# A change to a kernel

A Trainium2 kernel in raw Bass. Each change is traced through the code before it is run; then its result is given, and at the end why.

## The inputs

From the reference program:

~~~python
kernel_name = 'mk_adaln_d1_jaxref_r8_f5c877'
~~~

The reference program's inputs, by name, type and shape:

~~~text
L0_attn_x: float32 [8, 256, 128]
L0_attn_Wq: float32 [16, 128, 64]
L0_attn_Wk: float32 [16, 128, 64]
L0_attn_Wv: float32 [16, 128, 64]
L0_attn_Wp: float32 [1024, 128]
L0_attn_bp: float32 [128]
L0_attn_rel_table: float32 [33, 16]
L0_ffn_Wr: float32 [128, 8]
L0_ffn_br: float32 [8]
L0_ffn_W1: float32 [8, 128, 512]
L0_ffn_b1: float32 [8, 512]
L0_ffn_W2: float32 [8, 512, 128]
L0_ffn_b2: float32 [8, 128]
L0_ffn_gamma: float32 [128]
L0_ffn_beta: float32 [128]
L0_ffn_token_mask: int32 [4, 256]
L0_c: float32 [8, 128]
L0_wmod: float32 [128, 768]
~~~

## The kernel

This version passes the check below. Parts that the changes do not touch are left out, as marked.

~~~python
import concourse.bass as bass
from concourse import mybir
from contextlib import ExitStack
def adaln_attention_moe_kernel(nc, x, Wq, Wk, Wv, Wp, bp, rel_table, Wr, br, W1, b1, W2, b2,
                               gamma, beta, c, wmod, out):
    f32 = mybir.dt.float32
    f32r = mybir.dt.float32r
    bf16 = mybir.dt.bfloat16
    i32 = mybir.dt.int32
    ALU = mybir.AluOpType
    ACT = mybir.ActivationFunctionType
    X = mybir.AxisListType.X
    B, T, C = x.shape
    H, _, D = Wq.shape
    E, _, F = W1.shape
    P = 128
    REL = 16
    NT = B * T // P
    TPB = T // P
    assert (T, C, D, H, TPB) == (256, P, 64, 16, 2)
    CAP = -(-B * T * 5 // (4 * E))
    SLOTS = E * CAP
    TRASH = SLOTS
    HG = 4
    NHG = H // HG
    GROUPS = B * NHG
    UNROLL = 2 * NHG
    FT = F // P
    EPS = 1e-5
    NEG = -1e30
    SCALE = float(D) ** -0.5
    BAND = P + T - 1
    BITS = 30
    ROUNDS = BITS // 2
    MODS = 6
    SA, CA, GA, SB, CB, GB = range(MODS)
    ctx = ExitStack()
    with ctx:
        def sb(name, shape, dt=f32, within=ctx):
            return within.enter_context(nc.sbuf_tensor(name, shape, dt))
        def sem(name):
            return ctx.enter_context(nc.semaphore(name))
        mod_dram = nc.dram_tensor("mod_dram", [B, MODS * C], f32, kind="Internal").ap()
        band_dram = nc.dram_tensor("band_dram", [H, BAND], f32, kind="Internal").ap()
        xe_dram = nc.dram_tensor("xe_dram", [SLOTS, C], f32, kind="Internal").ap()
        ye_dram = nc.dram_tensor("ye_dram", [SLOTS + 1, C], f32, kind="Internal").ap()
        ident = sb("ident", [P, P])
        xr = sb("xr", [P, NT, C])
# ... lines 49 to 59 left out
        rstd = sb("rstd", [P, NT])
        rstd_all = sb("rstd_all", [P, NT])
        NEWTON = 3
        LN2_POOL_LINKS = 2
        nwt = sb("nwt", [P, 3, NT])
# ... lines 65 to 82 left out
        HI, LO = 0, 1
        attn = ExitStack()
        A_r = sb("A_r", [P, 2, H, C], f32r, attn)
        G_r = sb("G_r", [P, 2, H, C], f32r, attn)
# ... lines 87 to 94 left out
        stats2 = sb("stats2", [P, TPB, 6], f32, attn)
        mv2 = sb("mv2", [P, TPB, 2], f32, attn)
        nw2 = sb("nw2", [P, 4, TPB], f32, attn)
        gtmp = sb("gtmp", [P, 2, TPB, C], f32, attn)
        h_cur = sb("h_cur", [P, TPB, C], f32, attn)
        hTk = sb("hTk", [P, 2, 2, T], f32r, attn)
        start = ExitStack()
        wqkv = sb("wqkv", [P, 3, H, D], f32, start)
        wqT = sb("wqT", [P, H // 2, C], f32, start)
        wkT = sb("wkT", [P, H // 2, C], f32, start)
        wmod_sb = sb("wmod_sb", [P, MODS * C], f32, start)
        modrow = sb("modrow", [B, MODS, C], f32, start)
        wvT = sb("wvT", [P, H // 2, C], f32, start)
        wp_sb = sb("wp_sb", [P, H // 2, C], f32, start)
        start.close()
        h_r = sb("h_r", [P, 2, 2, TPB, C], f32r, attn)
        hTq = sb("hTq", [P, 2, 2, T], f32r, attn)
        kT = sb("kT", [P, 2, 2, HG, T], f32r, attn)
        pT0 = sb("pT0", [P, 2, 2, HG, T], f32r, attn)
        pT1 = sb("pT1", [P, 2, 2, HG, P], f32r, attn)
        uT = sb("uT", [P, 2, 2, HG, T], f32r, attn)
        band = sb("band", [H, BAND], f32, attn)
        tabT = sb("tabT", [H, 2 * REL + 1], f32, attn)
        cT = sb("cT", [P, B], f32, attn)
        silu = sb("silu", [P, 3, B], f32, attn)
        gsign = sb("gsign", [B, 2, C], f32, attn)
        attn.close()
        w1_sb = sb("w1_sb", [P, E, F])
        w2_sb = sb("w2_sb", [P, E, FT, C])
# ... lines 124 to 128 left out
        banks = ctx.enter_context(nc.psum_tensor("banks", [P, 8, 512], f32))
        KU, SP_, TP, OB, AUX, HT0 = (0, 1), (2, 3), (4, 5), 6, 7, 2
        ld_x0 = sem("ld_x0")
        ld_x, ld_w, ld_wp, ld_c, ld_mod, ld_tab, ld_small, ld_bias, st_band = (
            sem(n) for n in ("ld_x", "ld_w", "ld_wp", "ld_c", "ld_mod", "ld_tab", "ld_small",
                             "ld_bias", "st_band"))
        ld_w1, ld_w2 = sem("ld_w1"), sem("ld_w2")
        zero_set, zero_st = sem("zero_set"), sem("zero_st")
        id_set, id_made, band_made = sem("id_set"), sem("id_made"), sem("band_made")
        const_made = sem("const_made")
        silu_exp, silu_made = sem("silu_exp"), sem("silu_made")
        mod_ready, modrow_made, st_mod, ld_mod0, ld_modr = (
            sem(n) for n in ("mod_ready", "modrow_made", "st_mod", "ld_mod0", "ld_modr"))
        wt_ready, wt_high, wt_copied = sem("wt_ready"), sem("wt_high"), sem("wt_copied")
        stats_made, hn_chain = sem("stats_made"), sem("hn_chain")
        hr_high, hr_low, hTk_high, hTq_made = sem("hr_high"), sem("hr_low"), sem("hTk_high"), sem("hTq_made")
        k_high, t_high, u_high = sem("k_high"), sem("t_high"), sem("u_high")
# ... lines 146 to 174 left out
        def both(ap):
            return ap.unsqueeze(1).to_broadcast([P, TPB, C])
        LAG_S, LAG_T, LAG_U, LAG_O = 2, 3, 4, 5
        G_IN_STEP = ((10, 11), (12, 13))
        STEPS = GROUPS + 2 * NHG + 1
        def flip(ap):
            return ap.rearrange("p (t n) -> p t n", n=P)[:, :, ::-1]
        def heads_of(q):
            return slice(q % 2 + 8 * (q // 2 % 2), q % 2 + 8 * (q // 2 % 2) + 7, 2)
        class Links:
            def __init__(self, eng, chain, base=0, alone=False):
                self.eng, self.chain, self.count, self.alone = eng, chain, base, alone
            def __call__(self, ins):
                self.count = self.count + 1
                ins.then_inc(self.chain, 1)
                self.eng.wait_ge(self.chain, reached(self.eng, self.count) if self.alone else self.count)
        def rsqrt_steps(linked, scalar_op, tensor_op, y, a, var, out_):
            for k in range(NEWTON):
                linked(tensor_op(a, y, y, op=ALU.mult))
                linked(tensor_op(a, a, var, op=ALU.mult))
                linked(scalar_op(a, a, -0.5, 1.5, op0=ALU.mult, op1=ALU.add))
                linked(tensor_op(out_ if k == NEWTON - 1 else y, a, y, op=ALU.mult))
        wait_register = {}
        def reached(eng, value):
            if not isinstance(value, int):
                if eng not in wait_register:
                    wait_register[eng] = eng.alloc_register("reached")
                eng.reg_mov(wait_register[eng], value)
                value = wait_register[eng]
            eng.wait_ge(id_made, 1)
            return value
        def pT_part(r, a, k):
            part = pT1[:, r, a, :, :] if k == 2 else pT0[:, r, a, 2 * k:2 * k + 2, :]
            return part.rearrange("p h t -> p (h t)")
        def w_at(at):
            return at // NHG
        def has(at, lag):
            return 0 <= at - lag < GROUPS
        def attention(eng, step):
            for m in range(UNROLL):
                step(m, m, m // NHG)
            with eng.Fori(1, GROUPS // UNROLL) as i:
                for j in range(UNROLL):
                    step(UNROLL * i + j, UNROLL + j, 2 * i + j // NHG)
            for m in range(GROUPS, STEPS):
                step(m, m, m // NHG)
        @block.sync
        def _(sp):
            sp.dma_start(cT[:, :], c.rearrange("b k -> k b"), allow_slow_non_contiguous=True).then_inc(ld_c, 16)
            sp.dma_start(wmod_sb[:, :], wmod).then_inc(ld_mod, 16)
            sp.dma_start(wqkv[:, 0, :, :], Wq.rearrange("h c d -> c h d")).then_inc(ld_w, 16)
            sp.dma_start(wqkv[:, 1, :, :], Wk.rearrange("h c d -> c h d")).then_inc(ld_w, 16)
            x_tiles = x.rearrange("b (t p) n -> p (b t) n", p=P)
            sp.dma_start(xr[:, TPB:, :], x_tiles[:, TPB:, :]).then_inc(ld_x, 16)
            sp.dma_start(wqkv[:, 2, :, :], Wv.rearrange("h c d -> c h d")).then_inc(ld_wp, 16)
            sp.dma_start(wp_sb[:, :, :], Wp.rearrange("(g p) n -> p g n", p=P)).then_inc(ld_wp, 16)
            sp.wait_ge(modrow_made, 1)
            sp.dma_start(mod_dram, modrow[:, :, :].rearrange("b a n -> b (a n)")).then_inc(st_mod, 16)
            sp.wait_ge(st_mod, 16)
            sp.dma_start(mod[:, 0:2, :, :].rearrange("p b a n -> p b (a n)"), mod_dram[0:2, :].partition_broadcast(P)
                         ).then_inc(ld_mod0, 16)
            sp.wait_ge(band_made, 1)
            sp.dma_start(band_dram, band[:, :]).then_inc(st_band, 16)
            sp.wait_ge(st_band, 16)
            sp.dma_start(bias_sb[:, :, :], bass.AP(band_dram.tensor, 0, [[1, P], [BAND, H], [1, T]])
                         ).then_inc(ld_bias, 16)
            sp.dma_start(mod[:, 2:, :, :].rearrange("p b a n -> p b (a n)"), mod_dram[2:, :].partition_broadcast(P)
                         ).then_inc(ld_modr, 16)
            for dst, src in ((gamma_bc, gamma), (beta_bc, beta), (br_bc, br)):
                sp.dma_start(dst[:, :], src.partition_broadcast(P)).then_inc(ld_small, 16)
            sp.dma_start(b2_bc[:, :, :], b2.partition_broadcast(P)).then_inc(ld_small, 16)
            sp.dma_start(wr_sb[:, :], Wr).then_inc(ld_small, 16)
            sp.dma_start(b1_sb[:, :, :], b1.rearrange("e (f p) -> p e f", p=P), allow_slow_non_contiguous=True).then_inc(ld_small, 16)
            sp.wait_ge(zero_set, 1)
            for q in range(4):
                sp.dma_start(xe_dram.rearrange("(p a) n -> p (a n)", p=P)[:, 640 * q:640 * q + 640], zeros[:, :]
                             ).then_inc(zero_st, 16)
            sp.dma_start(ye_dram[TRASH:TRASH + 1, :], zeros[0:1, 0:C]).then_inc(zero_st, 16)
            sp.wait_ge(lg_copied, B + 1)
            sp.dma_start(w1_sb[:, :, :], W1.rearrange("e c f -> c e f")).then_inc(ld_w1, 16)
            sp.dma_start(w2_sb[:, :, :, :], W2.rearrange("e (f p) c -> p e f c", p=P)).then_inc(ld_w2, 16)
            sp.wait_ge(scattered, 2 * NT * 16)
            for q in range(E // 2):
                sp.dma_start(xe_sb[:, q, :, :],
                             xe_dram[q * 5 * P:(q + 1) * 5 * P, :].rearrange("(t p) n -> p t n", p=P)
                             ).then_inc(ld_xe[q], 16)
            for e in range(E):
                sp.wait_ge(y_copied, 2 * e + 2)
                sp.dma_start(ye_dram[e * CAP:e * CAP + 2 * P, :].rearrange("(t p) n -> p t n", p=P),
                             y_sb[:, e % 2, 0:2, :]).then_inc(st_y[e % 2], 16)
                sp.dma_start(ye_dram[e * CAP + 2 * P:(e + 1) * CAP, :],
                             y_sb[0:CAP - 2 * P, e % 2, 2, :]).then_inc(st_y[e % 2], 16)
            for s in range(4):
                sp.wait_ge(out_made, s + 1)
                sp.dma_start(out.rearrange("b (t p) n -> p (b t) n", p=P)[:, 4 * s:4 * s + 4, :],
                             y_got[1][:, 4 * s:4 * s + 4, :]).then_inc(st_out, 16)
            sp.wait_ge(st_out, 64)
# ... lines 272 to 296 left out
                def each(ap):
                    return ap[:, 2 * b:2 * b + TPB].unsqueeze(2).to_broadcast([P, TPB, C])
# ... lines 299 to 302 left out
            def step(m, at, w):
                if at == 0:
                    pool.wait_ge(stats_made, 1)
                    pool.wait_ge(ld_mod0, 16)
                if at == 1:
                    pool.wait_ge(ld_modr, 16)
                b = w - 2
                late = w_at(at) >= 2
                links = Links(pool, ln2_pool, LN2_POOL_LINKS * b, alone=True)
                def mods(k):
                    return mod[:, bass.ds(b, 1), k, :].to_broadcast([P, TPB, C])
                if at % NHG == 2 and late:
                    xb = xr[:, bass.ds(2 * b, TPB), :]
                    pool.wait_ge(attn_made, reached(pool, b + 1))
                    links(t_(gtmp[:, 1, :, :], gtmp[:, 0, :, :], mods(GA), op=ALU.mult))
                    t_(xb, xb, gtmp[:, 1, :, :], op=ALU.add).then_inc(x2_made, 1)
                if has(at, LAG_S):
                    n, r = m - LAG_S, at % 2
                    for k, (lo, hi) in enumerate(((0, P), (P, P + T))):
                        pool.wait_ge(inv_made, reached(pool, 2 * n + k + 1))
                        part = S2[:, r, :, lo:hi]
                        t_(part, part, rowinv[:, r, HG * k:HG * k + HG].unsqueeze(2)
                           .to_broadcast([P, HG, hi - lo]), op=ALU.mult).then_inc(normed, 1)
                if at % NHG == 0 and has(at, 0):
                    pool.wait_ge(hT_copied, reached(pool, w + 1))
                    if w_at(at) >= 2:
                        pool.wait_ge(s_ready, reached(pool, 3 * (m - 5) + 3))
                    for k in (HI, LO):
                        nc.gpsimd.tensor_copy(hTq[:, w_at(at) % 2, k, :].rearrange("p (t n) -> p t n", n=P),
                                              flip(hTk[:, w_at(at) % 2, k, :].bitcast(f32))).then_inc(hTq_made, 1)
                if at < B - 1:
                    input_of(at + 1)
                if at == B - 1:
                    nc.gpsimd.memset(hn[:, NT:, :], 0.0).then_inc(hn_chain, 4)
                if at % NHG == 3 and late:
                    links.count = LN2_POOL_LINKS * b + 1
                    pool.wait_ge(h2T_ready, reached(pool, w - 1))
                    pool.wait_ge(norm2_made, reached(pool, b + 1))
                    links(t_(gtmp[:, 1, :, :], gtmp[:, 0, :, :], mods(CB), op=ALU.mult))
                    t_(h2_cur[:, :, :], gtmp[:, 1, :, :], mods(SB), op=ALU.add).then_inc(h2_made, 1)
                    pool.wait_ge(h2_made, reached(pool, b + 2))
                    nc.gpsimd.tensor_copy(hn[:, bass.ds(2 * b, TPB), :], h2_cur[:, :, :]).then_inc(h2_kept, 1)
# ... lines 345 to 363 left out
        def _(act):
            act.dma_start(xr[:, 0:TPB, :], x[0].rearrange("(t p) n -> p t n", p=P)).then_inc(ld_x0, 16)
            act.dma_start(tabT[:, :], rel_table.rearrange("r h -> h r"), allow_slow_non_contiguous=True).then_inc(ld_tab, 16)
            act.dma_start(bp_bc[:, :], bp.partition_broadcast(P)).then_inc(ld_tab, 16)
            act.wait_ge(ld_c, 16)
            nc.scalar.activation(silu[:, 0, :], cT[:, :], ACT.Exp, scale=-1.0).then_inc(silu_exp, 1)
            def weights_out(q):
                act.wait_ge(wt_ready, q + 1)
                src = banks[:, 4 + q % 4, :]
                if q < 6:
                    dst = (wqT, wkT, wvT)[q // 2][:, 4 * (q % 2):4 * (q % 2) + 4, :].rearrange("p g n -> p (g n)")
                    nc.scalar.activation(dst, src, ACT.Copy).then_inc(wt_copied, 1)
                else:
                    dst = (A_r, G_r)[(q - 6) // 4][:, HI, heads_of(q - 6), :]
                    nc.scalar.activation(dst, src.rearrange("p (g n) -> p g n", g=4), ACT.Copy,
                                         scale=SCALE if q < 10 else 1.0).then_inc(wt_high, 1)
            for q in range(10):
                weights_out(q)
            def step(m, at, w):
                def exps(ks):
                    if not has(at, LAG_S):
                        return
                    n, r = m - LAG_S, at % 2
                    for k in ks:
                        h = k % HG
                        part = S2[:, r, h, P:P + T] if k // HG else S2[:, r, h, 0:P]
                        act.wait_ge(biased, 2 * HG * n + k + 1)
                        nc.scalar.activation(part, part, ACT.Exp, scale=-1.0,
                                             bias=rowmin[:, r, k:k + 1],
                                             accum_out=rowsum[:, r, k:k + 1]).then_inc(expd, 1)
                def t_part(k):
                    if not has(at, LAG_T):
                        return
                    n, r = m - LAG_T, (at - LAG_T) % 2
                    act.wait_ge(t_ready, 3 * n + k + 1)
                    if at - LAG_T >= 2:
                        act.wait_ge(u_ready, 2 * (m - 5) + 2)
                    nc.scalar.activation(pT_part(r, HI, k), banks[:, TP[(3 * (at - LAG_T) + k) % 2], :],
                                         ACT.Copy).then_inc(t_high, 1)
                def u_part(k):
                    if not has(at, LAG_U):
                        return
                    n = m - LAG_U
                    act.wait_ge(u_ready, 2 * n + k + 1)
                    if at - LAG_U >= 2:
                        act.wait_ge(o_ready, m - 5)
                    nc.scalar.activation(uT[:, at % 2, HI, 2 * k:2 * k + 2, :].rearrange("p h t -> p (h t)"),
                                         banks[:, KU[k], :], ACT.Copy).then_inc(u_high, 1)
                exps((0, 1, 2, 3))
                u_part(0)
                exps((4, 5))
                t_part(0)
                u_part(1)
                exps((6, 7))
                t_part(1)
                t_part(2)
                if has(at, 0):
                    for k in range(2):
                        act.wait_ge(k_ready, 2 * m + k + 1)
                        if at >= 2:
                            act.wait_ge(s_ready, 3 * (m - 2) + 3)
                        nc.scalar.activation(
                            kT[:, at % 2, HI, 2 * k:2 * k + 2, :].rearrange("p h t -> p (h t)"),
                            banks[:, KU[k], :], ACT.Copy).then_inc(k_high, 1)
                if at < 2:
                    for q in G_IN_STEP[at]:
                        weights_out(q)
                if at % NHG == 0 and 2 <= w_at(at) < B + 2:
                    act.wait_ge(o_ready, m - 4)
                    nc.scalar.activation(oT[:, :].rearrange("p (t n) -> p t n", n=P),
                                         flip(banks[:, OB, 0:T]), ACT.Copy).then_inc(oT_copied, 1)
            attention(act, step)
            act.wait_ge(top_made, 1)
# ... lines 437 to 445 left out
        def _(pe):
            mm, tr = nc.tensor.matmul, nc.tensor.transpose
            pe.wait_ge(const_made, 8)
            pe.wait_ge(id_made, 1)
            def weights(q):
                for g in range(4):
                    out_ = banks[:, 4 + q % 4, g * P:(g + 1) * P]
                    if q < 6:
                        gg = 4 * (q % 2) + g
                        last = tr(out_, wqkv[:, q // 2, 2 * gg:2 * gg + 2, :].rearrange("p h d -> p (h d)"),
                                  ident[:, :])
                        continue
                    h = range(H)[heads_of(q - 6)][g]
                    lo = D * (h % 2)
                    if q < 10:
                        l, r = wkT[lo:lo + D, h // 2, :], wqT[lo:lo + D, h // 2, :]
                    else:
                        l, r = wvT[lo:lo + D, h // 2, :], wp_sb[lo:lo + D, h // 2, :]
                    last = mm(out_, l, r, start=True, stop=True)
                last.then_inc(wt_ready, 1)
            pe.wait_ge(silu_made, 1)
            pe.wait_ge(ld_mod, 16)
            for k, (lo, hi) in enumerate(((0, 512), (512, MODS * C))):
                mm(banks[0:B, k, 0:hi - lo], silu[:, 1, :], wmod_sb[:, lo:hi],
                   start=True, stop=True).then_inc(mod_ready, 1)
            pe.wait_ge(ld_w, 32)
            for q in (0, 1, 2, 3):
                weights(q)
            pe.wait_ge(ld_wp, 32)
            for q in range(4, 10):
                pe.wait_ge(wt_copied, max(q - 3, 6 if q >= 6 else 0))
                weights(q)
            pe.wait_ge(hcur_made, 1)
            for t in range(TPB):
                last = tr(banks[:, HT0, t * P:(t + 1) * P], h_cur[:, t, :], ident[:, :])
            last.then_inc(hT_ready, 1)
            def mm3(out_, l, r, start, stop):
                mm(out_, l(HI), r(HI), start=start, stop=False)
                mm(out_, l(HI), r(LO), start=False, stop=False)
                return mm(out_, l(LO), r(HI), start=False, stop=stop)
            def step(m, at, w):
# ... lines 487 to 501 left out
                def transposed(k):
                    if not has(at, LAG_T):
                        return
                    n, r = m - LAG_T, (at - LAG_T) % 2
                    if k == 0:
                        pe.wait_ge(normed, 2 * n + 2)
                    if at - LAG_T > 0 or k == 2:
                        pe.wait_ge(t_copied, 3 * n + k - 1)
                    for q in range(4):
                        if k < 2:
# ... lines 512 to 557 left out
                if has(at, LAG_O):
                    n, r, g = m - LAG_O, (at - LAG_O) % 2, (at - LAG_O) % NHG
                    if at == LAG_O:
                        pe.wait_ge(wt_copied, 14)
                    pe.wait_ge(u_copied, 2 * n + 2)
                    if g == 0 and w_at(at) >= 2:
                        pe.wait_ge(oT_copied, w - 1)
# ... lines 565 to 577 left out
                if has(at, 0):
                    if at % NHG == 0:
                        pe.wait_ge(hT_copied, w + 1)
                    if at == 0:
                        pe.wait_ge(wt_copied, 10)
                    for k in range(2):
                        if has(at, LAG_U):
                            pe.wait_ge(u_copied, 2 * (m - LAG_U) + k + 1)
# ... lines 586 to 589 left out
                                       lambda a: A_r[:, a, HG * (at % NHG) + 2 * k + j, :],
                                       lambda a: hTk[:, w_at(at) % 2, a, :], True, True)
                        last.then_inc(k_ready, 1)
                if at < 2:
                    for q in G_IN_STEP[at]:
                        pe.wait_ge(wt_copied, q - 3)
                        weights(q)
                if at % NHG == 0 and w_at(at) >= 2:
                    pe.wait_ge(h2T_copied, w - 1)
# ... lines 599 to 607 left out
            def prefix(bank, mask):
                out_ = banks[:, bank, 0:NT * E].rearrange("p (t e) -> p t e", e=E)
                last = mm(out_, before_bf[:, :], mask, start=True, stop=False)
                for t in range(NT - 1):
                    last = mm(out_[:, t + 1:, :], ones_bf[:, :],
                              mask[:, t:t + 1, :].to_broadcast([P, NT - 1 - t, E]),
                              start=False, stop=t == NT - 2)
                return last
# ... lines 616 to 621 left out
            def expert_in(q):
                pe.wait_ge(ld_xe[q], 16)
                for k in range(2):
                    if q >= 1:
                        pe.wait_ge(x_copied, 2 * (q - 1) + k + 1)
                    for t in range(4 * k, min(4 * k + 4, 5)):
                        last = tr(banks[:, k, (t % 4) * P:(t % 4 + 1) * P], xe_sb[:, q, t, :], ident[:, :])
                    last.then_inc(x_ready, 1)
# ... lines 630 to 659 left out
        def _(dve):
            v = nc.vector
            link = Links(dve, dve_chain)
            def rsqrt(linked, out_, var, n):
                y, a = nwt[:, 1, 0:n], nwt[:, 2, 0:n]
                linked(v.tensor_scalar(nwt[:, 0, 0:n], var, EPS, None, op0=ALU.add))
                linked(v.tensor_scalar(a.bitcast(i32), nwt[:, 0, 0:n].bitcast(i32), 1, None,
                                       op0=ALU.logical_shift_right))
                linked(v.tensor_scalar(y.bitcast(i32), a.bitcast(i32), -1.0, float(0x5f3759df),
                                       op0=ALU.mult, op1=ALU.add))
                rsqrt_steps(linked, v.tensor_scalar, v.tensor_tensor, y, a, nwt[:, 0, 0:n], out_)
            dve.wait_ge(silu_exp, 1)
            link(v.tensor_scalar(silu[:, 1, :], silu[:, 0, :], 1.0, None, op0=ALU.add))
            link(v.reciprocal(silu[:, 2, :], silu[:, 1, :]))
# ... lines 674 to 690 left out
            def statistics(lo, hi, out_):
                for t in range(lo, hi):
                    last = v.bn_stats(stats[:, t, :], xr[:, t, :])
                link(last)
                for t in range(lo, hi):
                    last = v.bn_aggr(mv[:, t, :], stats[:, t, :])
                link(last)
                rsqrt(link, out_, mv[:, lo:hi, 1], hi - lo)
            dve.wait_ge(ld_x0, 16)
            statistics(0, TPB, rstd_all[:, 0:TPB])
            def weight_low(q):
                dve.wait_ge(wt_high, q - 5)
                half = (A_r, G_r)[(q - 6) // 4]
                v.scalar_tensor_tensor(half[:, LO, heads_of(q - 6), :],
                                       banks[:, 4 + q % 4, :].rearrange("p (g n) -> p g n", g=4),
                                       SCALE if q < 10 else 1.0,
                                       half[:, HI, heads_of(q - 6), :].bitcast(f32),
                                       op0=ALU.mult, op1=ALU.subtract).then_inc(wt_copied, 1)
            dve.wait_ge(ld_mod0, 16)
            for t in range(TPB):
                last = v.tensor_scalar(hn[:, t, :], xr[:, t, :], mv[:, t, 0:1], rstd_all[:, t:t + 1],
                                       op0=ALU.subtract, op1=ALU.mult)
            link(last)
            link(v.tensor_tensor(hn[:, 0:TPB, :], hn[:, 0:TPB, :], both(mod[:, 0, CA, :]), op=ALU.mult))
            v.tensor_tensor(h_cur[:, :, :], hn[:, 0:TPB, :], both(mod[:, 0, SA, :]), op=ALU.add
                            ).then_inc(hcur_made, 1)
            dve.wait_ge(ld_x, 16)
            statistics(TPB, NT, rstd_all[:, TPB:])
            v.tensor_copy(rstd[:, TPB:], rstd_all[:, TPB:]).then_inc(stats_made, 1)
            for q in range(6, 10):
                weight_low(q)
            dve.wait_ge(hT_ready, 1)
            v.tensor_copy(hTk[:, 0, HI, :], banks[:, HT0, 0:T]).then_inc(hTk_high, 1)
            dve.wait_ge(hTk_high, 1)
            v.tensor_tensor(hTk[:, 0, LO, :], banks[:, HT0, 0:T], hTk[:, 0, HI, :].bitcast(f32),
                            op=ALU.subtract).then_inc(hT_copied, 1)
            def ln2_ops(b):
                mean, var, a, z = mv2[:, :, 0], nw2[:, 3, :], nw2[:, 2, :], nw2[:, 1, :]
                stt = v.scalar_tensor_tensor
                yield lambda: [v.bn_stats(stats2[:, t, :], xr[:, bass.ds(2 * b + t, 1), :]) for t in range(TPB)]
                yield lambda: [v.bn_aggr(mv2[:, t, :], stats2[:, t, :]) for t in range(TPB)]
                yield lambda: [v.tensor_scalar(var, mv2[:, :, 1], EPS, None, op0=ALU.add)]
                yield lambda: [v.tensor_scalar(a.bitcast(i32), var.bitcast(i32), 1, None,
                                               op0=ALU.logical_shift_right)]
                yield lambda: [v.tensor_scalar(z.bitcast(i32), a.bitcast(i32), -1.0, float(0x5f3759df),
                                               op0=ALU.mult, op1=ALU.add)]
                for k in range(NEWTON):
                    yield lambda k=k: [stt(a, z, 0.25 ** k, z, op0=ALU.mult, op1=ALU.mult)]
                    yield lambda: [v.tensor_tensor(a, a, var, op=ALU.mult)]
                    yield lambda: [stt(z, a, -3.0, z, op0=ALU.add, op1=ALU.mult)]
                yield lambda: [v.tensor_scalar(z, z, (-0.5) ** NEWTON, None, op0=ALU.mult)]
                yield lambda: [v.tensor_scalar(gtmp[:, 0, t, :], xr[:, bass.ds(2 * b + t, 1), :],
                                               mv2[:, t, 0:1], nw2[:, 1, t:t + 1],
                                               op0=ALU.subtract, op1=ALU.mult) for t in range(TPB)]
            LN2_OPS = 7 + 3 * NEWTON
            ln2_left = {}
            def ln2(at, w, count=1):
                if at % NHG < 2 or w_at(at) < 2:
                    return
                b, key = w - 2, at // NHG
                if key not in ln2_left:
                    ln2_left[key] = list(ln2_ops(b))
                for _ in range(count):
                    done = LN2_OPS - len(ln2_left[key])
                    if done == LN2_OPS:
                        return
                    if done == 0:
                        dve.wait_ge(x2_made, reached(dve, b + 1))
                    else:
                        dve.wait_ge(ln2_dve, reached(dve, (LN2_OPS - 1) * b + done))
                    last = ln2_left[key].pop(0)()[-1]
                    last.then_inc(norm2_made if done == LN2_OPS - 1 else ln2_dve, 1)
            def step(m, at, w):
                def bias(k):
                    if not has(at, LAG_S):
                        return
                    n, r, g = m - LAG_S, at % 2, (at - LAG_S) % NHG
                    if at - LAG_S >= 2 and k == 0:
                        dve.wait_ge(t_ready, 3 * (m - 4) + 3)
                    bank = SP_[(3 * at + k) % 2]
                    dve.wait_ge(s_ready, reached(dve, 3 * n + k + 1))
                    if k == 0:
                        parts = [(banks[:, bank, h * P:(h + 1) * P], S2[:, r, h, 0:P],
                                  bias_sb[:, HG * g + h, P:T], h) for h in range(HG)]
                    else:
                        parts = [(banks[:, bank, (h % 2) * T:(h % 2 + 1) * T], S2[:, r, h, P:P + T],
                                  bias_sb[:, HG * g + h, :], HG + h) for h in (2 * k - 2, 2 * k - 1)]
                    for src, dst, row, col in parts:
                        v.tensor_tensor_reduce(out=dst, in0=src, in1=row, scale=-1.0, scalar=3e38,
                                               op0=ALU.add, op1=ALU.min,
                                               accum_out=rowmin[:, r, col:col + 1]).then_inc(biased, 1)
                def low(dst, src, high):
                    return v.tensor_tensor(dst, src, high.bitcast(f32), op=ALU.subtract)
                def t_low(k):
                    if not has(at, LAG_T):
                        return
                    n, r = m - LAG_T, (at - LAG_T) % 2
                    dve.wait_ge(t_high, 3 * n + k + 1)
                    low(pT_part(r, LO, k), banks[:, TP[(3 * (at - LAG_T) + k) % 2], :], pT_part(r, HI, k)
                        ).then_inc(t_copied, 1)
                def u_low(k):
                    if not has(at, LAG_U):
                        return
                    dve.wait_ge(u_high, 2 * (m - LAG_U) + k + 1)
                    part = [uT[:, at % 2, a, 2 * k:2 * k + 2, :].rearrange("p h t -> p (h t)") for a in (HI, LO)]
                    low(part[LO], banks[:, KU[k], :], part[HI]).then_inc(u_copied, 1)
                def inverse(k):
                    if not has(at, LAG_S):
                        return
                    n, r, part = m - LAG_S, at % 2, slice(HG * k, HG * k + HG)
                    dve.wait_ge(expd, 2 * HG * n + HG * (k + 1))
                    v.reciprocal(rowinv[:, r, part], rowsum[:, r, part]).then_inc(inv_made, 1)
# ... lines 803 to 860 left out
                if new:
                    dve.wait_ge(hTk_high, w + 2)
                    low(hTk[:, par, LO, :], banks[:, AUX, 0:T], hTk[:, par, HI, :]).then_inc(hT_copied, 1)
                if at < 2:
                    for q in G_IN_STEP[at]:
                        weight_low(q)
                if at % NHG == 0 and w_at(at) >= 2:
                    dve.wait_ge(lg_ready, w - 1)
                    v.tensor_tensor(lg[:, bass.ds(2 * (w - 2), TPB), :],
# ... lines 870 to 876 left out
            def r(k):
                return rt[:, k, :, :]
            def tok(k):
                return rv[:, k, :]
            def tok_e(k):
                return rv[:, k, :].unsqueeze(2).to_broadcast([P, NT, E])
            def best(src, m_, oh):
                link(v.tensor_reduce(tok(m_), src, axis=X, op=ALU.max))
                link(v.tensor_tensor(r(SCORE), src, tok_e(m_), op=ALU.is_equal))
                link(v.tensor_tensor(r(TMP), r(SCORE), r(LOWFIRST), op=ALU.mult))
                link(v.tensor_reduce(tok(BEST), r(TMP), axis=X, op=ALU.max))
                link(v.tensor_tensor(r(oh), r(TMP), tok_e(BEST), op=ALU.is_equal))
# ... lines 889 to 904 left out
                def linked(ins):
                    chain[0] += 1
                    ins.then_inc(search_chain, 1)
                    dve.wait_ge(search_chain, 6 * i + chain[0])
# ... lines 909 to 999 left out
_INS = ['L0_attn_x', 'L0_attn_Wq', 'L0_attn_Wk', 'L0_attn_Wv', 'L0_attn_Wp', 'L0_attn_bp',
        'L0_attn_rel_table', 'L0_ffn_Wr', 'L0_ffn_br', 'L0_ffn_W1', 'L0_ffn_b1', 'L0_ffn_W2',
        'L0_ffn_b2', 'L0_ffn_gamma', 'L0_ffn_beta', 'L0_c', 'L0_wmod']
_OUTS = [((8, 256, 128), 'float32')]
def kernel(**inputs):
# ... lines 1005 to 1010 left out
    for name in _INS:
        a = _np.ascontiguousarray(inputs[name])
        arrays[f"in_{name}_dram"] = a
        args.append(nc.dram_tensor(f"in_{name}_dram", a.shape, _mybir.dt.from_np(a.dtype), kind="ExternalInput").ap())
    for i, (shape, dtype) in enumerate(_OUTS):
        dt = _mybir.dt.from_np(_np.dtype(dtype))
        args.append(nc.dram_tensor(f"out_{i}_dram", shape, dt, kind="ExternalOutput").ap())
# ... lines 1018 to 1022 left out
~~~

## The check

Each version is built for the chip and then run in the instruction-level simulator with its race detector on. The run must end, and the outputs must be finite and agree with the reference within bounds. A version can fail by a data race, a semaphore race, a deadlock, NaN or inf, wrong values, a read of memory that it has not written, or a refusal by the build. The simulator fills memory that was never written with NaN and refuses most reads of bytes that still belong to an earlier tile.

## Change 1, to the kernel above

~~~diff
--- before.py
+++ after.py
@@ -99,25 +99,26 @@
         h_cur = sb("h_cur", [P, TPB, C], f32, attn)
         hTk = sb("hTk", [P, 2, 2, T], f32r, attn)
         start = ExitStack()
-        wqkv = sb("wqkv", [P, 3, H, D], f32, start)
+        wqk = sb("wqk", [P, 2, H, D], f32, start)
         wqT = sb("wqT", [P, H // 2, C], f32, start)
         wkT = sb("wkT", [P, H // 2, C], f32, start)
         wmod_sb = sb("wmod_sb", [P, MODS * C], f32, start)
         modrow = sb("modrow", [B, MODS, C], f32, start)
+        gsign = sb("gsign", [B, 2, C], f32, start)
+        band = sb("band", [H, BAND], f32, start)
+        wv = sb("wv", [P, H, D], f32, start)
         wvT = sb("wvT", [P, H // 2, C], f32, start)
         wp_sb = sb("wp_sb", [P, H // 2, C], f32, start)
         start.close()
         h_r = sb("h_r", [P, 2, 2, TPB, C], f32r, attn)
         hTq = sb("hTq", [P, 2, 2, T], f32r, attn)
         kT = sb("kT", [P, 2, 2, HG, T], f32r, attn)
+        uT = sb("uT", [P, 2, 2, HG, T], f32r, attn)
         pT0 = sb("pT0", [P, 2, 2, HG, T], f32r, attn)
         pT1 = sb("pT1", [P, 2, 2, HG, P], f32r, attn)
-        uT = sb("uT", [P, 2, 2, HG, T], f32r, attn)
-        band = sb("band", [H, BAND], f32, attn)
         tabT = sb("tabT", [H, 2 * REL + 1], f32, attn)
         cT = sb("cT", [P, B], f32, attn)
         silu = sb("silu", [P, 3, B], f32, attn)
-        gsign = sb("gsign", [B, 2, C], f32, attn)
         attn.close()
         w1_sb = sb("w1_sb", [P, E, F])
         w2_sb = sb("w2_sb", [P, E, FT, C])
@@ -139,7 +140,8 @@
         silu_exp, silu_made = sem("silu_exp"), sem("silu_made")
         mod_ready, modrow_made, st_mod, ld_mod0, ld_modr = (
             sem(n) for n in ("mod_ready", "modrow_made", "st_mod", "ld_mod0", "ld_modr"))
-        wt_ready, wt_high, wt_copied = sem("wt_ready"), sem("wt_high"), sem("wt_copied")
+        wt_ready, wt_high = sem("wt_ready"), sem("wt_high")
+        wT_copied, wt_low = sem("wT_copied"), sem("wt_low")
         stats_made, hn_chain = sem("stats_made"), sem("hn_chain")
         hr_high, hr_low, hTk_high, hTq_made = sem("hr_high"), sem("hr_low"), sem("hTk_high"), sem("hTq_made")
         k_high, t_high, u_high = sem("k_high"), sem("t_high"), sem("u_high")
@@ -175,12 +177,14 @@
         def both(ap):
             return ap.unsqueeze(1).to_broadcast([P, TPB, C])
         LAG_S, LAG_T, LAG_U, LAG_O = 2, 3, 4, 5
-        G_IN_STEP = ((10, 11), (12, 13))
+        TRANSPOSES, G_IN_STEP = (0, 1, 2, 3, 8, 9), ((), (8, 9), (10, 11, 12), (13,))
+        W_BANK = (4, 5, 6, 7, 4, 5, 6, 7, 4, 5, 6, 4, 5, 6)
         STEPS = GROUPS + 2 * NHG + 1
         def flip(ap):
             return ap.rearrange("p (t n) -> p t n", n=P)[:, :, ::-1]
         def heads_of(q):
-            return slice(q % 2 + 8 * (q // 2 % 2), q % 2 + 8 * (q // 2 % 2) + 7, 2)
+            k = (q - 4) if q < 8 else (q - 10)
+            return slice(k % 2 + 8 * (k // 2), k % 2 + 8 * (k // 2) + 7, 2)
         class Links:
             def __init__(self, eng, chain, base=0, alone=False):
                 self.eng, self.chain, self.count, self.alone = eng, chain, base, alone
@@ -188,12 +192,6 @@
                 self.count = self.count + 1
                 ins.then_inc(self.chain, 1)
                 self.eng.wait_ge(self.chain, reached(self.eng, self.count) if self.alone else self.count)
-        def rsqrt_steps(linked, scalar_op, tensor_op, y, a, var, out_):
-            for k in range(NEWTON):
-                linked(tensor_op(a, y, y, op=ALU.mult))
-                linked(tensor_op(a, a, var, op=ALU.mult))
-                linked(scalar_op(a, a, -0.5, 1.5, op0=ALU.mult, op1=ALU.add))
-                linked(tensor_op(out_ if k == NEWTON - 1 else y, a, y, op=ALU.mult))
         wait_register = {}
         def reached(eng, value):
             if not isinstance(value, int):
@@ -222,22 +220,22 @@
         def _(sp):
             sp.dma_start(cT[:, :], c.rearrange("b k -> k b"), allow_slow_non_contiguous=True).then_inc(ld_c, 16)
             sp.dma_start(wmod_sb[:, :], wmod).then_inc(ld_mod, 16)
-            sp.dma_start(wqkv[:, 0, :, :], Wq.rearrange("h c d -> c h d")).then_inc(ld_w, 16)
-            sp.dma_start(wqkv[:, 1, :, :], Wk.rearrange("h c d -> c h d")).then_inc(ld_w, 16)
+            sp.dma_start(wqk[:, 0, :, :], Wq.rearrange("h c d -> c h d")).then_inc(ld_w, 16)
+            sp.dma_start(wqk[:, 1, :, :], Wk.rearrange("h c d -> c h d")).then_inc(ld_w, 16)
             x_tiles = x.rearrange("b (t p) n -> p (b t) n", p=P)
             sp.dma_start(xr[:, TPB:, :], x_tiles[:, TPB:, :]).then_inc(ld_x, 16)
-            sp.dma_start(wqkv[:, 2, :, :], Wv.rearrange("h c d -> c h d")).then_inc(ld_wp, 16)
-            sp.dma_start(wp_sb[:, :, :], Wp.rearrange("(g p) n -> p g n", p=P)).then_inc(ld_wp, 16)
             sp.wait_ge(modrow_made, 1)
             sp.dma_start(mod_dram, modrow[:, :, :].rearrange("b a n -> b (a n)")).then_inc(st_mod, 16)
+            sp.wait_ge(band_made, 1)
+            sp.dma_start(band_dram, band[:, :]).then_inc(st_band, 16)
             sp.wait_ge(st_mod, 16)
             sp.dma_start(mod[:, 0:2, :, :].rearrange("p b a n -> p b (a n)"), mod_dram[0:2, :].partition_broadcast(P)
                          ).then_inc(ld_mod0, 16)
-            sp.wait_ge(band_made, 1)
-            sp.dma_start(band_dram, band[:, :]).then_inc(st_band, 16)
             sp.wait_ge(st_band, 16)
             sp.dma_start(bias_sb[:, :, :], bass.AP(band_dram.tensor, 0, [[1, P], [BAND, H], [1, T]])
                          ).then_inc(ld_bias, 16)
+            sp.dma_start(wv[:, :, :], Wv.rearrange("h c d -> c h d")).then_inc(ld_wp, 16)
+            sp.dma_start(wp_sb[:, :, :], Wp.rearrange("(g p) n -> p g n", p=P)).then_inc(ld_wp, 16)
             sp.dma_start(mod[:, 2:, :, :].rearrange("p b a n -> p b (a n)"), mod_dram[2:, :].partition_broadcast(P)
                          ).then_inc(ld_modr, 16)
             for dst, src in ((gamma_bc, gamma), (beta_bc, beta), (br_bc, br)):
@@ -369,15 +367,15 @@
             nc.scalar.activation(silu[:, 0, :], cT[:, :], ACT.Exp, scale=-1.0).then_inc(silu_exp, 1)
             def weights_out(q):
                 act.wait_ge(wt_ready, q + 1)
-                src = banks[:, 4 + q % 4, :]
-                if q < 6:
-                    dst = (wqT, wkT, wvT)[q // 2][:, 4 * (q % 2):4 * (q % 2) + 4, :].rearrange("p g n -> p (g n)")
-                    nc.scalar.activation(dst, src, ACT.Copy).then_inc(wt_copied, 1)
+                src = banks[:, W_BANK[q], :]
+                if q in TRANSPOSES:
+                    dst = {0: wqT, 1: wkT, 4: wvT}[q // 2][:, 4 * (q % 2):4 * (q % 2) + 4, :]
+                    nc.scalar.activation(dst.rearrange("p g n -> p (g n)"), src, ACT.Copy).then_inc(wT_copied, 1)
                 else:
-                    dst = (A_r, G_r)[(q - 6) // 4][:, HI, heads_of(q - 6), :]
+                    dst = (A_r if q < 8 else G_r)[:, HI, heads_of(q), :]
                     nc.scalar.activation(dst, src.rearrange("p (g n) -> p g n", g=4), ACT.Copy,
-                                         scale=SCALE if q < 10 else 1.0).then_inc(wt_high, 1)
-            for q in range(10):
+                                         scale=SCALE if q < 8 else 1.0).then_inc(wt_high, 1)
+            for q in range(8):
                 weights_out(q)
             def step(m, at, w):
                 def exps(ks):
@@ -425,7 +423,7 @@
                         nc.scalar.activation(
                             kT[:, at % 2, HI, 2 * k:2 * k + 2, :].rearrange("p h t -> p (h t)"),
                             banks[:, KU[k], :], ACT.Copy).then_inc(k_high, 1)
-                if at < 2:
+                if at < len(G_IN_STEP):
                     for q in G_IN_STEP[at]:
                         weights_out(q)
                 if at % NHG == 0 and 2 <= w_at(at) < B + 2:
@@ -448,32 +446,33 @@
             pe.wait_ge(const_made, 8)
             pe.wait_ge(id_made, 1)
             def weights(q):
+                if q in TRANSPOSES:
+                    pe.wait_ge(ld_w if q < 4 else ld_wp, 32)
+                    if q >= 8:
+                        pe.wait_ge(wt_low, 2)
+                    w_ = wqk[:, q // 2, :, :] if q < 4 else wv[:, :, :]
+                elif q < 8:
+                    pe.wait_ge(wT_copied, 4)
+                else:
+                    pe.wait_ge(wT_copied, 6)
+                    pe.wait_ge(wt_low, 5 if q == 13 else 4)
                 for g in range(4):
-                    out_ = banks[:, 4 + q % 4, g * P:(g + 1) * P]
-                    if q < 6:
+                    out_ = banks[:, W_BANK[q], g * P:(g + 1) * P]
+                    if q in TRANSPOSES:
                         gg = 4 * (q % 2) + g
-                        last = tr(out_, wqkv[:, q // 2, 2 * gg:2 * gg + 2, :].rearrange("p h d -> p (h d)"),
-                                  ident[:, :])
+                        last = tr(out_, w_[:, 2 * gg:2 * gg + 2, :].rearrange("p h d -> p (h d)"), ident[:, :])
                         continue
-                    h = range(H)[heads_of(q - 6)][g]
+                    h = range(H)[heads_of(q)][g]
                     lo = D * (h % 2)
-                    if q < 10:
-                        l, r = wkT[lo:lo + D, h // 2, :], wqT[lo:lo + D, h // 2, :]
-                    else:
-                        l, r = wvT[lo:lo + D, h // 2, :], wp_sb[lo:lo + D, h // 2, :]
-                    last = mm(out_, l, r, start=True, stop=True)
+                    l, r = (wkT, wqT) if q < 8 else (wvT, wp_sb)
+                    last = mm(out_, l[lo:lo + D, h // 2, :], r[lo:lo + D, h // 2, :], start=True, stop=True)
                 last.then_inc(wt_ready, 1)
             pe.wait_ge(silu_made, 1)
             pe.wait_ge(ld_mod, 16)
             for k, (lo, hi) in enumerate(((0, 512), (512, MODS * C))):
                 mm(banks[0:B, k, 0:hi - lo], silu[:, 1, :], wmod_sb[:, lo:hi],
                    start=True, stop=True).then_inc(mod_ready, 1)
-            pe.wait_ge(ld_w, 32)
-            for q in (0, 1, 2, 3):
-                weights(q)
-            pe.wait_ge(ld_wp, 32)
-            for q in range(4, 10):
-                pe.wait_ge(wt_copied, max(q - 3, 6 if q >= 6 else 0))
+            for q in range(8):
                 weights(q)
             pe.wait_ge(hcur_made, 1)
             for t in range(TPB):
@@ -505,6 +504,8 @@
                     n, r = m - LAG_T, (at - LAG_T) % 2
                     if k == 0:
                         pe.wait_ge(normed, 2 * n + 2)
+                    if at == LAG_T and k < 2:
+                        pe.wait_ge(wt_low, 6 + k)
                     if at - LAG_T > 0 or k == 2:
                         pe.wait_ge(t_copied, 3 * n + k - 1)
                     for q in range(4):
@@ -558,7 +559,7 @@
                 if has(at, LAG_O):
                     n, r, g = m - LAG_O, (at - LAG_O) % 2, (at - LAG_O) % NHG
                     if at == LAG_O:
-                        pe.wait_ge(wt_copied, 14)
+                        pe.wait_ge(wt_low, 8)
                     pe.wait_ge(u_copied, 2 * n + 2)
                     if g == 0 and w_at(at) >= 2:
                         pe.wait_ge(oT_copied, w - 1)
@@ -579,7 +580,7 @@
                     if at % NHG == 0:
                         pe.wait_ge(hT_copied, w + 1)
                     if at == 0:
-                        pe.wait_ge(wt_copied, 10)
+                        pe.wait_ge(wt_low, 4)
                     for k in range(2):
                         if has(at, LAG_U):
                             pe.wait_ge(u_copied, 2 * (m - LAG_U) + k + 1)
@@ -590,9 +591,8 @@
                                        lambda a: A_r[:, a, HG * (at % NHG) + 2 * k + j, :],
                                        lambda a: hTk[:, w_at(at) % 2, a, :], True, True)
                         last.then_inc(k_ready, 1)
-                if at < 2:
+                if at < len(G_IN_STEP):
                     for q in G_IN_STEP[at]:
-                        pe.wait_ge(wt_copied, q - 3)
                         weights(q)
                 if at % NHG == 0 and w_at(at) >= 2:
                     pe.wait_ge(h2T_copied, w - 1)
@@ -660,14 +660,20 @@
         def _(dve):
             v = nc.vector
             link = Links(dve, dve_chain)
+            def rsqrt_ops(out_, z, a, var, variance):
+                stt, ts = v.scalar_tensor_tensor, v.tensor_scalar
+                yield lambda: ts(var, variance, EPS, None, op0=ALU.add)
+                yield lambda: ts(a.bitcast(i32), var.bitcast(i32), 1, None, op0=ALU.logical_shift_right)
+                yield lambda: ts(z.bitcast(i32), a.bitcast(i32), -1.0, float(0x5f3759df),
+                                 op0=ALU.mult, op1=ALU.add)
+                for k in range(NEWTON):
+                    yield lambda k=k: stt(a, z, 0.25 ** k, z, op0=ALU.mult, op1=ALU.mult)
+                    yield lambda: v.tensor_tensor(a, a, var, op=ALU.mult)
+                    yield lambda: stt(z, a, -3.0, z, op0=ALU.add, op1=ALU.mult)
+                yield lambda: ts(out_, z, (-0.5) ** NEWTON, None, op0=ALU.mult)
             def rsqrt(linked, out_, var, n):
-                y, a = nwt[:, 1, 0:n], nwt[:, 2, 0:n]
-                linked(v.tensor_scalar(nwt[:, 0, 0:n], var, EPS, None, op0=ALU.add))
-                linked(v.tensor_scalar(a.bitcast(i32), nwt[:, 0, 0:n].bitcast(i32), 1, None,
-                                       op0=ALU.logical_shift_right))
-                linked(v.tensor_scalar(y.bitcast(i32), a.bitcast(i32), -1.0, float(0x5f3759df),
-                                       op0=ALU.mult, op1=ALU.add))
-                rsqrt_steps(linked, v.tensor_scalar, v.tensor_tensor, y, a, nwt[:, 0, 0:n], out_)
+                for op in rsqrt_ops(out_, nwt[:, 1, 0:n], nwt[:, 2, 0:n], nwt[:, 0, 0:n], var):
+                    linked(op())
             dve.wait_ge(silu_exp, 1)
             link(v.tensor_scalar(silu[:, 1, :], silu[:, 0, :], 1.0, None, op0=ALU.add))
             link(v.reciprocal(silu[:, 2, :], silu[:, 1, :]))
@@ -697,15 +703,16 @@
                 link(last)
                 rsqrt(link, out_, mv[:, lo:hi, 1], hi - lo)
             dve.wait_ge(ld_x0, 16)
-            statistics(0, TPB, rstd_all[:, 0:TPB])
+            dve.wait_ge(ld_x, 16)
+            statistics(0, NT, rstd_all[:, :])
+            v.tensor_copy(rstd[:, :], rstd_all[:, :]).then_inc(stats_made, 1)
             def weight_low(q):
-                dve.wait_ge(wt_high, q - 5)
-                half = (A_r, G_r)[(q - 6) // 4]
-                v.scalar_tensor_tensor(half[:, LO, heads_of(q - 6), :],
-                                       banks[:, 4 + q % 4, :].rearrange("p (g n) -> p g n", g=4),
-                                       SCALE if q < 10 else 1.0,
-                                       half[:, HI, heads_of(q - 6), :].bitcast(f32),
-                                       op0=ALU.mult, op1=ALU.subtract).then_inc(wt_copied, 1)
+                dve.wait_ge(wt_high, q - 3 if q < 8 else q - 5)
+                half = A_r if q < 8 else G_r
+                v.scalar_tensor_tensor(half[:, LO, heads_of(q), :],
+                                       banks[:, W_BANK[q], :].rearrange("p (g n) -> p g n", g=4),
+                                       SCALE if q < 8 else 1.0, half[:, HI, heads_of(q), :].bitcast(f32),
+                                       op0=ALU.mult, op1=ALU.subtract).then_inc(wt_low, 1)
             dve.wait_ge(ld_mod0, 16)
             for t in range(TPB):
                 last = v.tensor_scalar(hn[:, t, :], xr[:, t, :], mv[:, t, 0:1], rstd_all[:, t:t + 1],
@@ -714,10 +721,7 @@
             link(v.tensor_tensor(hn[:, 0:TPB, :], hn[:, 0:TPB, :], both(mod[:, 0, CA, :]), op=ALU.mult))
             v.tensor_tensor(h_cur[:, :, :], hn[:, 0:TPB, :], both(mod[:, 0, SA, :]), op=ALU.add
                             ).then_inc(hcur_made, 1)
-            dve.wait_ge(ld_x, 16)
-            statistics(TPB, NT, rstd_all[:, TPB:])
-            v.tensor_copy(rstd[:, TPB:], rstd_all[:, TPB:]).then_inc(stats_made, 1)
-            for q in range(6, 10):
+            for q in range(4, 8):
                 weight_low(q)
             dve.wait_ge(hT_ready, 1)
             v.tensor_copy(hTk[:, 0, HI, :], banks[:, HT0, 0:T]).then_inc(hTk_high, 1)
@@ -725,23 +729,12 @@
             v.tensor_tensor(hTk[:, 0, LO, :], banks[:, HT0, 0:T], hTk[:, 0, HI, :].bitcast(f32),
                             op=ALU.subtract).then_inc(hT_copied, 1)
             def ln2_ops(b):
-                mean, var, a, z = mv2[:, :, 0], nw2[:, 3, :], nw2[:, 2, :], nw2[:, 1, :]
-                stt = v.scalar_tensor_tensor
-                yield lambda: [v.bn_stats(stats2[:, t, :], xr[:, bass.ds(2 * b + t, 1), :]) for t in range(TPB)]
-                yield lambda: [v.bn_aggr(mv2[:, t, :], stats2[:, t, :]) for t in range(TPB)]
-                yield lambda: [v.tensor_scalar(var, mv2[:, :, 1], EPS, None, op0=ALU.add)]
-                yield lambda: [v.tensor_scalar(a.bitcast(i32), var.bitcast(i32), 1, None,
-                                               op0=ALU.logical_shift_right)]
-                yield lambda: [v.tensor_scalar(z.bitcast(i32), a.bitcast(i32), -1.0, float(0x5f3759df),
-                                               op0=ALU.mult, op1=ALU.add)]
-                for k in range(NEWTON):
-                    yield lambda k=k: [stt(a, z, 0.25 ** k, z, op0=ALU.mult, op1=ALU.mult)]
-                    yield lambda: [v.tensor_tensor(a, a, var, op=ALU.mult)]
-                    yield lambda: [stt(z, a, -3.0, z, op0=ALU.add, op1=ALU.mult)]
-                yield lambda: [v.tensor_scalar(z, z, (-0.5) ** NEWTON, None, op0=ALU.mult)]
+                yield lambda: [v.bn_stats(stats2[:, t, :], xr[:, bass.ds(2 * b + t, 1), :]) for t in range(TPB)][-1]
+                yield lambda: [v.bn_aggr(mv2[:, t, :], stats2[:, t, :]) for t in range(TPB)][-1]
+                yield from rsqrt_ops(nw2[:, 1, :], nw2[:, 1, :], nw2[:, 2, :], nw2[:, 3, :], mv2[:, :, 1])
                 yield lambda: [v.tensor_scalar(gtmp[:, 0, t, :], xr[:, bass.ds(2 * b + t, 1), :],
                                                mv2[:, t, 0:1], nw2[:, 1, t:t + 1],
-                                               op0=ALU.subtract, op1=ALU.mult) for t in range(TPB)]
+                                               op0=ALU.subtract, op1=ALU.mult) for t in range(TPB)][-1]
             LN2_OPS = 7 + 3 * NEWTON
             ln2_left = {}
             def ln2(at, w, count=1):
@@ -758,7 +751,7 @@
                         dve.wait_ge(x2_made, reached(dve, b + 1))
                     else:
                         dve.wait_ge(ln2_dve, reached(dve, (LN2_OPS - 1) * b + done))
-                    last = ln2_left[key].pop(0)()[-1]
+                    last = ln2_left[key].pop(0)()
                     last.then_inc(norm2_made if done == LN2_OPS - 1 else ln2_dve, 1)
             def step(m, at, w):
                 def bias(k):
@@ -861,9 +854,10 @@
                 if new:
                     dve.wait_ge(hTk_high, w + 2)
                     low(hTk[:, par, LO, :], banks[:, AUX, 0:T], hTk[:, par, HI, :]).then_inc(hT_copied, 1)
-                if at < 2:
+                if at < len(G_IN_STEP):
                     for q in G_IN_STEP[at]:
-                        weight_low(q)
+                        if q not in TRANSPOSES:
+                            weight_low(q)
                 if at % NHG == 0 and w_at(at) >= 2:
                     dve.wait_ge(lg_ready, w - 1)
                     v.tensor_tensor(lg[:, bass.ds(2 * (w - 2), TPB), :],
~~~

### Trace

1. The hunks, in order.
- Layout: `wqkv` becomes `wqk` (2 slices) and `wv`. `gsign` and `band` move from `attn` into `start`. `uT` moves ahead of `pT0` and `pT1`.
- Semaphores: `wt_copied` becomes `wT_copied` (transposes) and `wt_low` (LO halves).
- Constants: `TRANSPOSES`, a four-step `G_IN_STEP`, `W_BANK`, and a new `heads_of`. `rsqrt_steps` goes.
- Sync queue: the band store is issued earlier. The `wv` and `wp_sb` loads are issued after the `st_band` wait.
- ACT: `weights_out` is renumbered, with 8 items before the steps.
- PE: waits sit inside `weights`, and there are new waits in `transposed`, at LAG_O and at step 0.
- DVE: `rsqrt_ops` is shared, statistics run once over NT, `weight_low` is renumbered, and the ln2 lambdas return one instruction.

2. Layout in bytes from the end of `hTk`.
- `start`: wqk 0–8192, wqT –12288, wkT –16384, wmod_sb –19456, modrow –22528, gsign –23552, band (383·4 = 1532, taken as 1536) –25088, wv –29184, wvT –33280, wp_sb –37376.
- `attn`: h_r 0–4096, hTq –8192, kT –24576, uT –40960, pT0 –57344, pT1 –65536.
- The `attn` tail shrinks by `band` and `gsign`. `start` ends at 37376, well inside it. Space is no issue.

3. Can `uT` overwrite `wvT` or `wp_sb` too early? Their last readers are the q = 13 matmuls, issued at the end of PE step 3. The first write of `uT` is in `u_part` at `at` = 4, behind `act.wait_ge(u_ready, 2 * n + k + 1)`. That increment comes from PE matmuls of step 4. The Trainium skill's tensor engine page states that MATMULs start and complete in program order, so q = 13 has finished. The LO half waits on `u_high`. `wv` was read still earlier, by q = 8 and 9. Had `pT0` stayed there, step 3 would have collided, so the swap fits the new schedule.

4. Can `kT` overwrite what lies under it? `kT[:, 0]` is 8192–16384, over wqT and wkT. Their readers q = 4..7 precede the k matmuls on PE, and the write waits `k_ready`. `kT[:, 1, HI]` is 16384–20480, over wmod_sb (read early by PE) and part of modrow. modrow is read by the `mod_dram` store. Sync waits `st_mod` before the `ld_mod0` load, DVE waits `ld_mod0` before `hcur_made`, and PE waits that before `hT_ready`. The modrow reads are ordered.

5. `kT[:, 1, LO]` is 20480–24576, over the rest of modrow, gsign and the first 1024 bytes of `band` on 16 partitions. Is the band store finished before the LO write of step 1? The reader is `sp.dma_start(band_dram, band[:, :]).then_inc(st_band, 16)`. It is issued before the `ld_mod0` load, but the sync queue waits `st_band` only after that load is issued. DMA issue order alone does not in general give completion order, and is not taken as proof here. A wait on `ld_bias`, `ld_modr` or `ld_wp` does prove it. Pool waits `ld_modr` at step 1. PE waits `ld_wp` in q = 8, after its k matmuls of step 1. The DVE wait on `ld_bias` is not in the printed `bias(k)`, so it is in left-out lines. If it stands at step 0 or 1 ahead of the k low part, the order holds. This is left undecided here.

6. gsign's uses are left out, most likely around the modrow computation. If they precede `modrow_made`, the chain of step 4 covers them. The part of `band` under `uT` (24576–25084) is written at step 4, after bias has been consumed.

7. h_r and hTq lie over `wqk`. Pool's hTq write waits `hT_copied`, which follows PE's q = 0..3. The first writer of h_r is left out. Both have the same offsets over the Wq bytes as before, and the transposes still precede `hT_ready` on PE.

8. PSUM banks, by hand. q = 0..3 use banks 4..7, and ACT raises `wT_copied` to 4. q = 4..7 reuse them after `wT_copied >= 4`. DVE's lows of 4..7 wait `wt_high` 1..4 and raise `wt_low` to 4. q = 8, 9 (step 1, banks 4, 5) wait `wt_low >= 2`, which means lows 4 and 5 are done. q = 10 (bank 6) waits `wt_low >= 4`, so low 6 is done. q = 11, 12 (banks 4, 5) wait `wT_copied >= 6`, so q = 8 and 9 are copied. q = 13 (bank 6) waits `wt_low >= 5`, and the fifth low is q = 10.

9. Handover to later users. `transposed(0)` at step 3 uses bank 4 and waits `wt_low` 6, the low of q = 11. k = 1 uses bank 5 and waits 7, the low of q = 12. k = 2 waits `t_copied`. Bank 6 as OB at step 5 and `G_r` wait `wt_low` 8. `A_r` at step 0 waits 4. All eight increments exist, and each semaphore has one incrementing engine.

10. Does any cycle form? `wt_ready` counts q + 1 in the order 0..13, matching ACT. `wt_high` for q = 10..13 is 5..8, matching `q - 5`. PE step 3 waits for lows 11 and 12, which are at the end of DVE step 2. Those wait for ACT at the end of step 2, which waits for PE at the end of step 2. Every edge goes back. q = 8 waits `ld_wp` 32, whose DMAs need only `modrow_made`, `band_made`, `st_mod` and `st_band`; none comes from a step in the printed lines.

11. Operands: q = 0, 1 read `wqk[:, 0]`, q = 2, 3 `wqk[:, 1]`, and q = 8, 9 `wv`. The ACT dictionary sends q//2 = 0, 1, 4 to wqT, wkT, wvT. `heads_of` gives starts 0, 1, 8, 9 for q = 4..7 and for q = 10..13, as before. The scale is SCALE for `q < 8`, both on ACT and on DVE.

12. Is the new rsqrt right? With z = (-2)^k·y, a = z²·0.25^k·var = y²·var, and (a − 3)·z = (-2)^(k+1)·y·(1.5 − 0.5a). The final factor (-0.5)^3 undoes (-2)^3. The chain emits 13 links, each waited on through `Links.count`, so nothing is hard-coded. ln2 has 2 + 13 + 1 = 16 operations, equal to `LN2_OPS`. Each lambda now yields one instruction, which matches `pop(0)()`.

13. `stats_made` now fires before DVE writes `hn` and `h_cur`. Does pool get ahead? Pool at step 0 waits `stats_made` and `ld_mod0`, then `pool.wait_ge(hT_copied, reached(pool, w + 1))` with value 1 before `input_of(1)`. `hT_copied` follows DVE's writes and PE's read of `h_cur`. The wait on `ld_x` covers tiles 2..15, and nwt holds NT = 16 columns.

14. Old names `wt_copied`, `wqkv` and `rsqrt_steps` have no remaining printed use. Left-out lines cannot be judged on this.

15. Weighing. Bank counts, semaphore values, arithmetic and the `uT` overlay all close. The riskiest access is the step 1 write of `kT[:, 1, LO]` over the tail of modrow, gsign and `band`. The modrow part closes by `sp.wait_ge(st_mod, 16)`; the band part is left undecided. No printed line shows a fault, so the forecast is a pass, with a data race on `band` as the main alternative.

Verdict before the run: it passes the check (chance of passing: 64 in 100).

### Result

The version passed the check.

## Why change 1 passed

A near version failed with a semaphore race:

~~~text
SemaphoreRace: PE (I-1811) waits for semaphore $102 ld_w >= 16, which can be met by SP (I-54) (incremented it to 16) and also by SP (I-55) (incremented it to 32): on hardware the wait may pass after either.
~~~

From that version to this one:

~~~diff
--- before.py
+++ after.py
@@ -448,5 +448,5 @@
             def weights(q):
                 if q in TRANSPOSES:
-                    pe.wait_ge(*((ld_w, 16 * (q // 2 + 1)) if q < 4 else (ld_wp, 32)))
+                    pe.wait_ge(ld_w if q < 4 else ld_wp, 32)
                     if q >= 8:
                         pe.wait_ge(wt_low, 2)
~~~

Both weight loads raise one semaphore: `sp.dma_start(wqk[:, 0, :, :], ...)` and `sp.dma_start(wqk[:, 1, :, :], ...)` each end in `.then_inc(ld_w, 16)`. SP waits for neither in between. The near version made q = 0 and 1 wait for `16 * (q // 2 + 1)` = 16, so that the Wq transposes could start early. The message says that PE's wait for `ld_w >= 16` can be met by SP (I-54) or by SP (I-55), likely the Wq and Wk loads.

The deciding rule comes from the message and from the Trainium skill's DMA page. Up to 16 engines finish independently, so two transfers in flight on one semaphore can fill a partial count between them. A count of 16 then does not prove that Wq has landed, and the transposes could read stale bytes.

This version has `pe.wait_ge(ld_w if q < 4 else ld_wp, 32)`. The two loads add 32 in all, so the wait passes only when both have landed. The same holds for `ld_wp`, which the `wv` and `wp_sb` loads raise by 16 each: q = 8 reads only `wv` but waits for 32. The kernel before the change had this protection as `pe.wait_ge(ld_w, 32)` ahead of its transposes.

The simulator pass leaves timing on a chip unproven (not run).

The trace in hindsight. The forecast was right. One detail in step 7 is false: `hTq`, at 4096 to 8192, lies over the Wk slice `wqk[:, 1]`, and only `h_r` lies over the Wq bytes; the offsets are unchanged and its conclusion stands. The trace did not test the place where the near version broke: no step asks whether a wait on `ld_w` below 32 would be safe, and step 10 treats the full count of 32 on `ld_wp` only as a question of deadlock. Steps 3, 4, 8, 9 and 12 close overlays, banks and arithmetic with numbers that recount correctly. Step 5 left the store of `band` open against the write of `kT[:, 1, LO]`: bytes 23552 to 24576 do overlap. The run reported no race there, which settles that doubt for the simulator only. Steps 5, 6, 7 and 14 rest partly on left-out lines.

To carry over. When waits on loads are moved into a helper, add up every DMA increment of the semaphore that can be in flight together, and accept only the full sum: a smaller threshold does not name the first load, even when both are issued in order on one queue.
